# A change to a kernel

A Trainium2 kernel in raw Bass. Each change is traced through the code before it is run; then its result is given, and at the end why.

## The inputs

From the reference program:

~~~python
kernel_name = 'mk_lm_tower_d2_tok_ids1024_r4_16020e'
~~~

The reference program's inputs, by name, type and shape:

~~~text
x: int32 [16, 256]
L0_tok_W_E: float32 [50257, 256]
L0_attn_ln1_g: float32 [256]
L0_attn_ln1_b: float32 [256]
L0_attn_ln2_g: float32 [256]
L0_attn_ln2_b: float32 [256]
L0_attn_Wr: float32 [256, 256]
L0_attn_Ww: float32 [256, 256]
L0_attn_Wk: float32 [256, 256]
L0_attn_Wv: float32 [256, 256]
L0_attn_Wo: float32 [256, 256]
L0_attn_time_decay: float32 [256]
L0_attn_time_first: float32 [256]
L0_attn_Wkey: float32 [1024, 256]
L0_attn_Wval: float32 [256, 1024]
L0_attn_Wrec: float32 [256, 256]
L0_ffn_W1: float32 [8, 256, 1024]
L0_ffn_b1: float32 [8, 1024]
L0_ffn_W2: float32 [8, 1024, 256]
L0_ffn_b2: float32 [8, 256]
L0_ffn_Wr: float32 [256, 8]
L0_ffn_br: float32 [8]
L1_attn_Wk: float32 [256, 256]
L1_attn_Wr: float32 [256, 256]
L1_attn_Wo: float32 [256, 256]
L1_attn_time_decay: float32 [256]
L1_attn_time_first: float32 [256]
L1_ffn_n1_w: float32 [256]
L1_ffn_n2_w: float32 [256]
L1_ffn_wq: float32 [256, 256]
L1_ffn_wk: float32 [256, 256]
L1_ffn_wv: float32 [256, 256]
L1_ffn_wo: float32 [256, 256]
L1_ffn_qn_w: float32 [16]
L1_ffn_kn_w: float32 [16]
L1_ffn_gate_w: float32 [4, 256]
L1_ffn_e0_up: float32 [512, 256]
L1_ffn_e0_down: float32 [256, 512]
L1_ffn_e1_w1: float32 [512, 256]
L1_ffn_e1_w2: float32 [512, 256]
L1_ffn_e1_down: float32 [256, 512]
L1_ffn_e2_l1: float32 [512, 256]
L1_ffn_e2_l2: float32 [512, 512]
L1_ffn_e2_l3: float32 [512, 512]
L1_ffn_e2_l4: float32 [256, 512]
L1_ffn_e3_down: float32 [256, 256]
L1_ffn_e3_up: float32 [512, 256]
L1_ffn_e3_out: float32 [256, 512]
~~~

## The kernel

This version passes the check below. Parts that the changes do not touch are left out, as marked.

~~~python
import concourse.bass as bass
from concourse import mybir
from contextlib import ExitStack
F32 = mybir.dt.float32
BF16 = mybir.dt.bfloat16
I32 = mybir.dt.int32
U32 = mybir.dt.uint32
ALU = mybir.AluOpType
ACT = mybir.ActivationFunctionType
AX = mybir.AxisListType
P = 128
BATCH, SEQ, D = 16, 256, 256
N = BATCH * SEQ
KC = D // P
TT = 512
EPS1 = 1.1920929e-07
TILES = N // TT
# ... lines 18 to 22 left out
F0 = 1024
OFF_A = {}
_at = 0
for _name, _k, _n in (("Ww", D, D), ("Wk", D, D), ("Wv", D, D), ("Wr", D, D), ("Wo", D, D),
                      ("Wrec", D, D), ("Wkey", D, F0), ("Wval", F0, D)):
# ... lines 28 to 33 left out
HEADS, HD = 16, 16
ZERO = 64
DZ = D - ZERO
E1, HID = 4, 512
OFF_C = {}
_at = 0
for _name, _k, _n in (("Wk", D, D), ("Wr", D, D), ("Wo", D, D),
                      ("wqk", D, 2 * D), ("wv", D, D), ("wo", D, DZ),
                      ("e0_up", D, HID), ("e0_down", HID, DZ),
                      ("e1_w1", D, HID), ("e1_w2", D, HID), ("e1_down", HID, DZ),
                      ("e2_l1", D, HID), ("e2_l2", HID, HID), ("e2_l3", HID, HID), ("e2_l4", HID, DZ),
                      ("e3_down", D, D), ("e3_up", D, HID), ("e3_out", HID, DZ)):
# ... lines 46 to 48 left out
PIECES = E0 * TILES
PIECE_E, PIECE_C = COLS_E // TILES, COLS_C // PIECES
# ... lines 51 to 59 left out
class Steps:
    def __init__(self, eng, count):
        self.eng, self.count = eng, count
    def begin(self, t):
        self.t, self.n = t, 0
    def done(self, ins):
        ins.then_inc(self.count.sem, 1)
        self.n += 1
    def settle(self):
        self.eng.wait_ge(self.count.sem, self.count.at(self.t, self.n))
    def end(self):
        assert self.n == self.count.per, (self.n, self.count.per)
class Chip:
    pass
def phase_load(nc, c):
    CH = 1024
    NCH = COLS_A // CH
    with ExitStack() as x:
        stage = x.enter_context(nc.sbuf_tensor("stage_a", [P, NCH, CH], F32))
# ... lines 79 to 87 left out
        def _(sp):
            for dst, src in ((c.tok, c.i["tok"]), (c.vec, c.i["vec"]), (c.b1, c.i["b1"]),
# ... lines 90 to 93 left out
            for k in range(NCH):
                sp.dma_start(stage[:, k, :], c.i["WA"][:, k * CH:(k + 1) * CH]).then_inc(s_w[k], 16)
            sp.wait_ge(s_v, 8 * 16)
        @block.scalar
        def _(act):
            act.wait_ge(s_v, 8 * 16)
            act.activation(c.dec[:, 0:4], c.vec[:, VEC["decay0"]:VEC["decay0"] + 4], ACT.Exp).then_inc(s_d, 1)
            for k in range(NCH):
                act.wait_ge(s_w[k], 16)
                act.activation(c.WA_hi[:, k * CH:(k + 1) * CH], stage[:, k, :], ACT.Copy).then_inc(s_hi, 1)
        @block.vector
        def _(dve):
# ... lines 106 to 116 left out
            for w, rest, parts in zip(c.rw, c.rw_rest, c.rw3):
                dve.tensor_copy(parts[:, 0, :], w[:, :]).then_inc(s_p, 1)
            for n, (w, rest, parts) in enumerate(zip(c.rw, c.rw_rest, c.rw3)):
                dve.wait_ge(s_p, 2)
                dve.tensor_tensor(rest[:, :], w[:, :], parts[:, 0, :], ALU.subtract).then_inc(s_p, 1)
            for n, (w, rest, parts) in enumerate(zip(c.rw, c.rw_rest, c.rw3)):
                dve.wait_ge(s_p, 4)
                dve.tensor_copy(parts[:, 1, :], rest[:, :]).then_inc(s_p, 1)
            for n, (w, rest, parts) in enumerate(zip(c.rw, c.rw_rest, c.rw3)):
                dve.wait_ge(s_p, 6)
                dve.tensor_tensor(parts[:, 2, :], rest[:, :], parts[:, 1, :], ALU.subtract).then_inc(s_p, 1)
            for k in range(NCH):
                dve.wait_ge(s_hi, k + 1)
                dve.tensor_tensor(c.WA_lo[:, k * CH:(k + 1) * CH], stage[:, k, :],
# ... lines 131 to 150 left out
ORDER_A = "ag c0 bx b0 d0 b1 c1 b2 c2 z0 c3 z1 a0 c4 an c5 c6 a1".split()
def phase_a(nc, c):
    KA, KF, KB = 5, 14, 20
    with ExitStack() as x:
        def sb(name, shape, dt=F32):
            return x.enter_context(nc.sbuf_tensor("a_" + name, shape, dt))
        def count(name, per):
            return Count(x.enter_context(nc.semaphore("a_" + name)), per)
        fb = [x.enter_context(nc.psum_tensor(f"a_front{k}", [P, TT], F32)) for k in range(4)]
        bb = [x.enter_context(nc.psum_tensor(f"a_back{k}", [P, TT], F32)) for k in range(4)]
        emb, h0, x1, xn = (sb(n, [P, SUB * D]) for n in ("emb", "h0", "x1", "xn"))
        fst, bst = sb("fst", [P, SUB, 6]), sb("bst", [P, SUB, 6])
        fmv, bmv = sb("fmv", [P, SUB, 2]), sb("bmv", [P, SUB, 2])
        frs, brs = sb("frs", [P, 6, SUB]), sb("brs", [P, 2, SUB])
# ... lines 165 to 176 left out
        f_var, f_rstd = count("f_var", 1), count("f_rstd", 1)
        b_var, b_rstd = count("b_var", 2), count("b_rstd", 2)
        f_pool, b_pool = count("f_pool", 6), count("b_pool", 2)
        xn_ready, xnT = count("xn_ready", 1), count("xnT", KC)
# ... lines 181 to 191 left out
        a_steps, f_steps, b_steps = count("a_steps", KA), count("f_steps", KF), count("b_steps", KB)
        W = {n: (o, w) for n, (o, w) in OFF_A.items()}
        def wslice(part, name, kc, lo, n):
            o, w = W[name]
            return part[:, o + kc * w + lo:o + kc * w + lo + n]
        def braid(*stages):
            for o in ORDER_A:
                for stage in stages:
                    if o in stage:
                        stage[o]()
        def run(eng, A, B, C, D):
            braid(A(0))
            braid(A(1), B(0))
            braid(A(2), B(1), C(0))
            with eng.Fori(1, TILES - 2) as t:
                braid(A(t + 2), B(t + 1), C(t), D(t - 1))
            braid(B(TILES - 1), C(TILES - 2), D(TILES - 3))
            braid(C(TILES - 1), D(TILES - 2))
            braid(D(TILES - 1))
        block = x.enter_context(nc.Block())
        @block.gpsimd
        def _(pool):
# ... lines 214 to 223 left out
            def stage_a(t):
# ... lines 225 to 239 left out
                def a0():
                    v, a, r1, b_, d_, r2 = (fmv[:, :, 1],) + tuple(frs[:, k, :] for k in range(5))
                    steps = ((a, v, c.eps[:, 0:SUB], ALU.add), (r1, a, c.eps[:, 4:4 + SUB], ALU.pow),
                             (b_, r1, r1, ALU.mult), (d_, b_, v, ALU.mult), (a, d_, c.eps[:, 0:SUB], ALU.add))
                    pool.wait_ge(f_var.sem, f_var.at(t))
# ... lines 245 to 249 left out
                    pool.tensor_tensor(frs[:, 5, :], r1, r2, ALU.mult).then_inc(f_rstd.sem, 1)
# ... lines 251 to 262 left out
            def stage_c(t):
                def b0():
                    rstd(bmv, brs, b_var, b_rstd, b_pool, t, 0)
                def b1():
# ... lines 267 to 279 left out
                return {"c0": b0, "c1": b1, "c2": low(0, 1), "c3": low(2, 3), "c4": low(4, 5), "c5": low(6, 7), "c6": b6}
            run(pool, stage_a, stage_b, stage_c, lambda t: {})
        @block.scalar
        def _(act):
# ... lines 284 to 299 left out
            def stage_b(t):
# ... lines 301 to 316 left out
                return {"b0": exps(0), "b1": exps(1), "z0": fz(0), "z1": fz(1)}
            def stage_c(t):
                def b1():
                    affine(bb[2:4], yf, yhi, VEC["ln2_g"], VEC["ln2_b"], xn2T, y_hi, y_lo, t)
                def relus(*ks):
                    def f():
                        if ks[0] == 0:
                            for j in range(2):
                                act.wait_ge(rec_ps.sem, rec_ps.at(t, j + 1))
                                act.activation(tr2[:, j * TT:(j + 1) * TT], bb[j][:, :], ACT.Tanh,
                                               scale=0.5).then_inc(tr2_ready.sem, 1)
                        for k in ks:
                            act.wait_ge(up_ps.sem, up_ps.at(t, k + 1))
                            act.wait_ge(sq_ready.sem, sq_ready.at(t, max(k - 1, 0)))
                            act.activation(u[:, k % 2, :], bb[2 + k % 2][:, :], ACT.Relu).then_inc(u_ready.sem, 1)
# ... lines 332 to 336 left out
                return {"c1": b1, "c2": relus(0, 1), "c3": relus(2, 3), "c4": relus(4, 5), "c5": relus(6, 7)}
            def stage_d(t):
                def b7():
                    for k in range(KC):
                        act.wait_ge(xmT.sem, xmT.at(t, k + 1))
                        act.activation(c.xT_hi[:, bass.ds(t * TT + k * N, TT)], bb[2 + k][:, :],
# ... lines 343 to 346 left out
        def _(dve):
            SA, F, S = Steps(dve, a_steps), Steps(dve, f_steps), Steps(dve, b_steps)
            def norm(S, src, dst, st, mv, rs, var, rstd, t, n, ready=None):
                S.settle()
                for s in range(SUB):
                    S.done(dve.bn_stats(st[:, s, :], src[:, s * D:(s + 1) * D]))
                S.settle()
                S.done(dve.tensor_copy(c.scr[:, 0:1], c.scr[:, 1:2]))
                for s in range(SUB):
                    i = dve.bn_aggr(mv[:, s, :], st[:, s, :])
                i.then_inc(var.sem, 1)
                dve.wait_ge(rstd.sem, rstd.at(t, n + 1))
                for s in range(SUB):
                    i = dve.tensor_scalar(dst[:, s * D:(s + 1) * D], src[:, s * D:(s + 1) * D], mv[:, s, 0:1],
                                          rs[:, 1, s:s + 1], ALU.subtract, ALU.mult)
                    if ready is None or s < SUB - 1:
                        S.done(i)
                if ready is not None:
                    i.then_inc(ready.sem, 1)
            def stage_a(t):
                def a0():
                    SA.begin(t)
# ... lines 369 to 372 left out
                    for s in range(SUB):
                        SA.done(dve.bn_stats(fst[:, s, :], h0[:, s * D:(s + 1) * D]))
                    SA.settle()
                    SA.done(dve.tensor_copy(c.scr[:, 0:1], c.scr[:, 1:2]))
                    for s in range(SUB):
                        i = dve.bn_aggr(fmv[:, s, :], fst[:, s, :])
                    i.then_inc(f_var.sem, 1)
                    SA.end()
                def an():
                    dve.wait_ge(f_rstd.sem, f_rstd.at(t))
                    for s in range(SUB):
                        i = dve.tensor_scalar(xn[:, s * D:(s + 1) * D], h0[:, s * D:(s + 1) * D], fmv[:, s, 0:1],
                                              frs[:, 5, s:s + 1], ALU.subtract, ALU.mult)
                    i.then_inc(xn_ready.sem, 1)
                return {"a0": a0, "an": an}
            def stage_b(t):
                def bx():
                    F.begin(t)
                    dve.wait_ge(x2_ready.sem, x2_ready.at(t, 0))
                    for s in range(SUB):
                        dve.tensor_scalar(x1[:, s * D:(s + 1) * D], h0[:, s * D:(s + 1) * D], fmv[:, s, 0:1],
                                          frs[:, 1, s:s + 1], ALU.subtract, ALU.mult).then_inc(x1_ready.sem, 1)
# ... lines 395 to 415 left out
                def fz(k):
                    def f():
# ... lines 418 to 425 left out
                        if k == KC - 1:
                            F.end()
                    return f
                return {"bx": bx, "b0": recur(0), "b1": recur(1), "z0": fz(0), "z1": fz(1)}
            def stage_c(t):
                def b0():
                    S.begin(t)
                    dve.wait_ge(x1_ready.sem, x1_ready.at(t))
                    for j in range(2):
                        q = slice(j * TT, (j + 1) * TT)
                        dve.wait_ge(o_ps.sem, o_ps.at(t, j + 1))
                        dve.tensor_tensor(x2[:, q], x1[:, q], bb[j][:, :], ALU.add).then_inc(x2_ready.sem, 1)
                    dve.wait_ge(x2_ready.sem, x2_ready.at(t))
                    norm(S, x2, xn2, bst, bmv, brs, b_var, b_rstd, t, 0, xn2_ready)
                def b6():
                    dve.wait_ge(tr2_ready.sem, tr2_ready.at(t))
                    dve.wait_ge(val_ps.sem, val_ps.at(t))
                    for j in range(2):
                        q = slice(j * TT, (j + 1) * TT)
                        dve.scalar_tensor_tensor(mix[:, q], tr2[:, q], 1.0, bb[j][:, :], ALU.add,
# ... lines 446 to 452 left out
                    norm(S, hs, mix, bst, bmv, brs, b_var, b_rstd, t, 1, xm_ready)
                    S.done(dve.tensor_copy(c.h[:, bass.ds(t * SUB * D, SUB * D)], hs[:, :]))
                    S.end()
                return {"c0": b0, "c6": b6}
            def stage_d(t):
                def b7():
                    for k in range(KC):
                        at = bass.ds(t * TT + k * N, TT)
                        dve.wait_ge(xm_hi.sem, xm_hi.at(t, k + 1))
                        dve.tensor_tensor(c.xT_lo[:, at], bb[2 + k][:, :], c.xT_hi[:, at],
# ... lines 463 to 466 left out
        def _(pe):
# ... lines 468 to 488 left out
            def stage_a(t):
                def a1():
                    pe.wait_ge(xn_ready.sem, xn_ready.at(t))
                    pe.wait_ge(tr_ready.sem, tr_ready.at(t, 0))
                    transposes(xn, fb, xnT)
                return {"a1": a1}
            def stage_b(t):
                def f2():
# ... lines 497 to 513 left out
                return {"b0": f2, "b1": f3, "b2": f4}
            def stage_c(t):
                def b0():
# ... lines 517 to 519 left out
                    for s in range(SUB):
                        m = token_major(bb[s // 2][:, (s % 2) * D:(s % 2 + 1) * D], "Wo", s, zhi, zlo)
                        if s % 2:
                            m.then_inc(o_ps.sem, 1)
                def b1():
                    pe.wait_ge(xn2_ready.sem, xn2_ready.at(t))
                    pe.wait_ge(xm_lo.sem, xm_lo.at(t, 0))
                    transposes(xn2, bb[2:4], xn2T)
                def up(k):
                    if k >= 2:
                        pe.wait_ge(u_ready.sem, u_ready.at(t, k - 1))
                    feature_major(bb[2 + k % 2], "Wkey", k, yhi, ylo, up_ps, None, None)
                def down(k):
# ... lines 533 to 537 left out
                    for s in range(SUB):
                        for j, (wp, xp) in enumerate(((c.WA_hi, khi), (c.WA_lo, khi), (c.WA_hi, klo))):
                            m = pe.matmul(bb[s // 2][:, (s % 2) * D:(s % 2 + 1) * D], xp[:, k, s * P:(s + 1) * P],
# ... lines 541 to 545 left out
                def b2():
# ... lines 547 to 549 left out
                    for s in range(SUB):
                        m = token_major(bb[s // 2][:, (s % 2) * D:(s % 2 + 1) * D], "Wrec", s, yhi, ylo)
# ... lines 552 to 565 left out
                return {"c0": b0, "c1": b1, "c2": b2, "c3": pairs(0), "c4": pairs(2), "c5": pairs(4), "c6": b6}
            def stage_d(t):
                def b7():
                    pe.wait_ge(xm_ready.sem, xm_ready.at(t))
                    pe.wait_ge(u_ready.sem, u_ready.at(t))
                    transposes(mix, bb[2:4], xmT)
                return {"d0": b7}
            run(pe, stage_a, stage_b, stage_c, stage_d)
def phase_b(nc, c):
    with ExitStack() as x:
        def sb(name, shape, dt=F32):
            return x.enter_context(nc.sbuf_tensor("b_" + name, shape, dt))
        def count(name, per, base=0):
            return Count(x.enter_context(nc.semaphore("b_" + name)), per, base)
# ... lines 580 to 582 left out
        stage = [sb(f"stage{j}", [P, PIECE_E + PIECE_C]) for j in range(2)]
        b1 = [sb(f"b1_{p}", [P, HC0]) for p in range(2)]
        f = sb("f", [P, 4, TT])
        b2 = sb("b2", [P, E0 * D])
        rb = x.enter_context(nc.psum_tensor("b_logits", [P, TILES * SUB * E0], F32))
        lg, ex, sel, m8 = (f[:, j, 0:TILES * SUB * 8].rearrange("p (s e) -> p s e", e=8) for j in range(4))
        rsum = sb("rsum", [P, 2, TILES * SUB])
        lg_ps, lg_shift, lg_exp, w_ready, b2_in = (count(n, 1) for n in ("lg_ps", "lg_shift", "lg_exp", "w_ready", "b2_in"))
        r_steps = count("r_steps", TILES * SUB + 6)
# ... lines 592 to 598 left out
        def run(eng, step, begin=None):
            def expert(e, par, more):
                if begin:
                    begin(e, par)
                with eng.Fori(0, TILES // 2) as tp:
                    for j in range(2):
                        step(e, par, tp, j, more)
            with eng.Fori(0, E0 // 2 - 1) as pair:
# ... lines 607 to 612 left out
        def _(sp):
            sp.dma_start(b2[:, :], c.i["b2"].partition_broadcast(P)).then_inc(b2_in.sem, 16)
            for p in range(TILES):
                if p >= 2:
                    sp.wait_ge(w_lo.sem, p - 1)
                sp.dma_start(stage[p % 2][:, :], c.i["WP"][p, :, :]).then_inc(landed[p % 2].sem, 16)
            def step(e, par, tp, j, more):
                if more:
                    g = e * TILES + tp * 2 + (TILES + j)
                    sp.wait_ge(w_lo.sem, g - 1)
                    sp.dma_start(stage[j][:, :], c.i["WP"][bass.ds(g, 1), :, :].rearrange("g p n -> (g p) n")
# ... lines 624 to 626 left out
        def _(act):
            def high(buf, j, piece, piece_c):
                act.activation(c.WC_hi[:, bass.ds(piece_c * PIECE_C, PIECE_C)], stage[j][:, PIECE_E:], ACT.Copy)
                act.activation(buf[:, bass.ds(piece * PIECE_E, PIECE_E)], stage[j][:, 0:PIECE_E],
                               ACT.Copy).then_inc(w_hi.sem, 1)
            for p in range(TILES):
# ... lines 633 to 637 left out
            def step(e, par, tp, j, more):
                g = e * TILES + tp * 2 + j
                for k in range(HC0):
# ... lines 641 to 644 left out
                    if k == HC0 - 1 and more:
                        act.wait_ge(landed[j].sem, (e * (TILES // 2) + tp + (TILES // 2 + 1)) * 16)
                    act.activation(f[:, k % 4, :], ub[k % 4][:, :], ACT.Gelu, bias=b1[par][:, k:k + 1])
                    act.activation(ghi[:, k, :], ub[k % 4][:, :], ACT.Gelu,
                                   bias=b1[par][:, k:k + 1]).then_inc(g_hi.sem, 1)
                if more:
                    high(W_hi[1 - par], j, tp * 2 + j, g + TILES)
            run(act, step)
        @block.vector
        def _(dve):
            def low(hi, lo, j, piece, piece_c):
                q = bass.ds(piece_c * PIECE_C, PIECE_C)
                dve.tensor_tensor(c.WC_lo[:, q], stage[j][:, PIECE_E:], c.WC_hi[:, q], ALU.subtract)
                q = bass.ds(piece * PIECE_E, PIECE_E)
                dve.tensor_tensor(lo[:, q], stage[j][:, 0:PIECE_E], hi[:, q], ALU.subtract).then_inc(w_lo.sem, 1)
            dve.memset(c.scr[:, 0:1], 0.0).then_inc(g_lo.sem, 1)
            dve.memset(c.scr[:, 1:2], 0.0).then_inc(out_used.sem, 1)
            R = Steps(dve, r_steps)
            R.begin(0)
            dve.wait_ge(lg_ps.sem, 1)
            R.done(dve.tensor_tensor(lg[:, :, :], rb[:, :].rearrange("p (s e) -> p s e", e=E0),
                                     c.br[:, :].unsqueeze(1).to_broadcast([P, TILES * SUB, E0]), ALU.add))
            R.settle()
            for s in range(TILES * SUB):
                R.done(dve.max(m8[:, s, :], lg[:, s, :]))
            R.settle()
            R.done(dve.tensor_tensor(sel[:, :, :], lg[:, :, :], m8[:, :, 1:2].to_broadcast([P, TILES * SUB, E0]),
                                     ALU.is_ge))
            R.settle()
            dve.tensor_tensor(lg[:, :, :], lg[:, :, :], m8[:, :, 0:1].to_broadcast([P, TILES * SUB, E0]),
# ... lines 675 to 684 left out
            R.done(dve.tensor_tensor(c.w0[:, :].rearrange("p (s e) -> p s e", e=E0), sel[:, :, :],
                                     rsum[:, 1, :].unsqueeze(2).to_broadcast([P, TILES * SUB, E0]), ALU.mult))
            R.settle()
            R.end()
            for p in range(1, TILES):
# ... lines 690 to 692 left out
            def begin(e, par):
                dve.tensor_copy(b1[par][:, :], c.b1[:, bass.ds(e * HC0, HC0)]).then_inc(b1_ready.sem, 1)
            def step(e, par, tp, j, more):
                g = e * TILES + tp * 2 + j
# ... lines 697 to 700 left out
                if more:
                    dve.wait_ge(w_hi.sem, g + (TILES + 1))
                    low(W_hi[1 - par], W_lo[1 - par], j, tp * 2 + j, g + TILES)
# ... lines 704 to 716 left out
            run(dve, step, begin)
        @block.tensor
        def _(pe):
            for s in range(TILES * SUB):
# ... lines 721 to 725 left out
            def step(e, par, tp, j, more):
                g = e * TILES + tp * 2 + j
# ... lines 728 to 748 left out
                pe.wait_ge(w_lo.sem, (e + 1) * TILES)
# ... lines 750 to 756 left out
            run(pe, step)
def heads_order(b, fill):
    steps = []
    for h in range(HEADS):
        steps.append("S%d" % (b * HEADS + h))
        if h >= 2:
            steps.append("V%d" % (b * HEADS + h - 2))
        if h in fill:
# ... lines 765 to 776 stand in the diff
        def sb(name, shape, dt=F32):
            return x.enter_context(nc.sbuf_tensor("c_" + name, shape, dt))
        def count(name, per):
            return Count(x.enter_context(nc.semaphore("c_" + name)), per)
        fb = [x.enter_context(nc.psum_tensor(f"c_front{k}", [P, TT], F32)) for k in range(4)]
        bb = [x.enter_context(nc.psum_tensor(f"c_back{k}", [P, TT], F32)) for k in range(4)]
        room = [c.xT_hi[:, :].bitcast(F32), c.xT_lo[:, :].bitcast(F32)]
        at = [0, 0]
        def reuse(n, which):
# ... lines 786 to 788 left out
        h2 = sb("h2", [P, SUB * D])
        xn = sb("xn", [P, SUB * D])
        fst, fmv, frs = sb("fst", [P, SUB, 6]), sb("fmv", [P, SUB, 2]), sb("frs", [P, 5, SUB])
# ... lines 792 to 821 left out
        hid_hi = [sb(f"hid_hi{n}", [P, HID // P, TT], BF16) for n in range(3)]
        hid_lo = [sb(f"hid_lo{n}", [P, HID // P, TT], BF16) for n in range(3)]
        g = sb("g", [P, 2, TT])
        sl, sl2 = sb("sl", [P, TT]), sb("sl2", [P, TT])
# ... lines 826 to 829 left out
        f_var, f_rstd, f_pool = count("f_var", 2), count("f_rstd", 2), count("f_pool", 6)
        b_var, b_rstd, b_pool = count("b_var", 1), count("b_rstd", 1), count("b_pool", 3)
        xn_ready, xnT, x_hi, x_lo = count("xn_ready", 3), count("xnT", 3 * KC), count("x_hi", 3 * KC), count("x_lo", 3 * KC)
        k_ps, r_ps, kv_ready, tr_ready = (count(n, KC) for n in ("k_ps", "r_ps", "kv_ready", "tr_ready"))
        arg_ready, exp_ready, z_ready, z_hi, z_lo = (count(n, KC) for n in ("arg_ready", "exp_ready", "z_ready", "z_hi", "z_lo"))
        o_ps, h2_ready = count("o_ps", 2), count("h2_ready", 2)
        qk_ps, v_ps, qk_sq, v_hi, v_lo, ss_ready, q_rstd, _, q_stack, k_stack = (
            count(n, SUB * m) for n, m in (("qk_ps", 1), ("v_ps", 1), ("qk_sq", 1), ("v_hi", 1), ("v_lo", 1),
                                           ("ss_ready", 1), ("q_rstd", 1), ("q_pool", 0), ("q_stack", 1), ("k_stack", 1)))
        qkT_ps, qkT_ready = count("qkT_ps", 2 * SUB), count("qkT_ready", 2 * SUB)
        S_ps, mx_ready = count("S_ps", 12 * SEQS), count("mx_ready", 12 * SEQS)
        np_ready, negT_ps, negT_ready = (count(n, SEQS) for n in ("np_ready", "negT_ps", "negT_ready"))
        P_ps, p_f, p_hi, p_lo, pv_ps = (count(n, HEADS * SEQS) for n in ("P_ps", "p_f", "p_hi", "p_lo", "pv_ps"))
        ou_ready = count("ou_ready", 2 * SEQS)
# ... lines 844 to 850 stand in the diff
        for n, (name, src, ks_, dst, cs) in enumerate((
                ("e2_l1", None, KC, 0, HC), ("e0_up", None, KC, 2, HC), ("e2_l2", 0, HC, 1, HC),
                ("e2_l3", 1, HC, 0, HC), ("e3_down", None, KC, 2, KC), ("e3_up", 2, KC, 1, HC))):
            UPS[name] = (src, ks_, dst, cs)
        WORK = [("up", "e2_l1"), ("up", "e0_up"), ("up", "e2_l2"), ("down", "e0_down", 0, 2),
                ("up", "e2_l3"), ("up", "e3_down"), ("up", "e3_up"), ("down", "e2_l4", 2, 0),
                ("gated", None), ("down", "e3_out", 3, 1), ("down", "e1_down", 1, 0)]
        first_up, first_hid, first_down, nu, nh, nd = {}, {}, {}, 0, 0, 0
        hid_of = {}
        for w in WORK:
# ... lines 861 to 863 left out
            elif w[0] == "gated":
                first_up["e1"], first_hid["e1"] = nu, nh
                nu, nh = nu + 2 * HC, nh + HC
# ... lines 867 to 869 left out
        NU, NH, ND = nu, nh, nd
# ... lines 871 to 874 left out
        gate_th, gate_sl = count("gate_th", HC), count("gate_sl", HC)
        hi_ready, lo_ready = count("hi_ready", NH), count("lo_ready", NH)
        down_ps, down_used = count("down_ps", ND), count("down_used", ND * SUB)
        CHUNKS = [(w, k) for w in WORK for k in range(UPS[w[1]][3] if w[0] == "up" else HC)]
# ... lines 879 to 886 left out
                    steps["w%d" % n] = lambda w=w, k=k: down(*w[1:], k)
            return steps
        order = ORDER_C.split()
        assert sum(int(o) for o in order if o.isdigit()) == len(CHUNKS), len(CHUNKS)
        ORDER, n = [], 0
        for o in order:
            if o.isdigit():
                ORDER += ["w%d" % (n + j) for j in range(int(o))]
# ... lines 895 to 911 stand in the diff
            return [8 * ((n - 8) // 2) + n % 2 + 2 * j for j in range(4)]
        def W(part, name, k, lo, n):
            o, w = OFF_C[name]
            return part[:, o + k * w + lo:o + k * w + lo + n]
        block = x.enter_context(nc.Block())
        @block.sync
        def _(sp):
            with sp.Fori(0, TILES) as t:
# ... lines 920 to 923 left out
            sp.wait_ge(stored.sem, 16 * TILES)
        @block.gpsimd
        def _(pool):
# ... lines 927 to 939 left out
            def front(t):
                def both_norms():
                    v, a, r1, b_, d_, r2 = (fmv[:, :, 1],) + tuple(frs[:, k, :] for k in range(5))
                    steps = ((a, v, c.eps[:, 0:SUB], ALU.add), (r1, a, c.eps[:, 4:4 + SUB], ALU.pow),
                             (b_, r1, r1, ALU.mult), (d_, b_, v, ALU.mult), (a, d_, c.eps[:, 8:8 + SUB], ALU.add))
                    pool.wait_ge(f_var.sem, f_var.at(t, 2))
                    for k, (o, p_, q, op) in enumerate(steps):
                        pool.tensor_tensor(o, p_, q, op).then_inc(f_pool.sem, 1)
                        pool.wait_ge(f_pool.sem, f_pool.at(t, k + 2))
                    pool.tensor_tensor(r2, a, c.eps[:, 4:4 + SUB], ALU.pow).then_inc(f_rstd.sem, 1)
                def low(n):
                    def f():
                        for k in range(KC):
                            pool.wait_ge(x_hi.sem, x_hi.at(t, n * KC + k + 1))
                            pool.tensor_tensor(xlo[:, k, :], xf[:, k, :], xhi[:, k, :],
                                               ALU.subtract).then_inc(x_lo.sem, 1)
                    return f
                def qnorm(s):
                    def f():
                        pool.wait_ge(ss_ready.sem, ss_ready.at(t, s + 1))
                        if s >= 2 or not isinstance(t, int) or t > 0:
                            pool.wait_ge(k_stack.sem, k_stack.at(t, s - 1))
                        pool.tensor_tensor(qrs[:, s % 2, :], ms[:, s % 2, :],
                                           c.eps[:, 4:5].to_broadcast([P, 2 * HEADS]), ALU.pow).then_inc(q_rstd.sem, 1)
                    return f
                def low_weights(n):
                    def f():
                        pool.wait_ge(p_hi.sem, p_hi.at(t, n + 1))
                        pool.tensor_tensor(pl[:, n % PB, :], pf[:, n % PB, :], ph[:, n % PB, :],
                                           ALU.subtract).then_inc(p_lo.sem, 1)
                    return f
                return {"f0": lambda: rstd(fmv, frs, f_var, f_rstd, f_pool, t, 0, 0, True), "f1": low(0),
                        "f5": both_norms, "f6": low(1), "f13": low(2), **{"Q%d" % s: qnorm(s) for s in range(SUB)},
                        **{"S%d" % n: low_weights(n) for n in range(SEQS * HEADS)}}
            def back(t):
                def low(h, dst, k):
                    pool.wait_ge(hi_ready.sem, hi_ready.at(t, h + 1))
                    pool.tensor_tensor(hid_lo[dst][:, k, :], g[:, h % 2, :], hid_hi[dst][:, k, :],
                                       ALU.subtract).then_inc(lo_ready.sem, 1)
                def b1():
                    for k in range(KC):
                        pool.wait_ge(y_hi.sem, y_hi.at(t, k + 1))
                        pool.tensor_tensor(ylo[:, k, :], yf[:, k, :], yhi[:, k, :], ALU.subtract).then_inc(y_lo.sem, 1)
                return {"b0": lambda: rstd(bmv, brs, b_var, b_rstd, b_pool, t, 0, 0, False), "b1": b1,
                        **chunks(up=lambda name, k: low(first_hid[name] + k, UPS[name][2], k),
                                 gated=lambda k: low(first_hid["e1"] + k, 0, k))}
            run(pool, front, back)
        @block.scalar
        def _(act):
# ... lines 989 to 995 left out
            def front(t):
# ... lines 997 to 1012 left out
                def f2():
# ... lines 1014 to 1061 left out
                return {"f1": split(0, None), "f2": f2, "R0": exps(0), "Z0": zsplit(0), "R1": exps(1), "Z1": zsplit(1),
                        "f6": split(1, VEC["n1_w"]), "f13": split(2, None),
# ... lines 1064 to 1066 left out
            def back(t):
                def b1():
                    halves(bb[2:4], yf, yhi, VEC["n2_w"], ynT, y_hi, y_lo, t, 0, 0)
                    act.wait_ge(lg_shift.sem, lg_shift.at(t))
                    act.activation(pr[:, :, :], lg[:, :, :], ACT.Exp).then_inc(lg_exp.sem, 1)
                def gelu(name, k):
                    u, h, dst = first_up[name] + k, first_hid[name] + k, UPS[name][2]
                    act.wait_ge(up_ps.sem, up_ps.at(t, u + 1))
                    act.wait_ge(lo_ready.sem, lo_ready.at(t, max(h - 1, 0)))
                    act.activation(g[:, h % 2, :], bb[2 + u % 2][:, :], ACT.Gelu)
                    act.activation(hid_hi[dst][:, k, :], bb[2 + u % 2][:, :], ACT.Gelu).then_inc(hi_ready.sem, 1)
                def gated(k):
                    u, h = first_up["e1"] + 2 * k, first_hid["e1"] + k
                    act.wait_ge(up_ps.sem, up_ps.at(t, u + 1))
                    act.activation(sl[:, :], bb[2][:, :], ACT.Tanh, scale=0.5).then_inc(gate_th.sem, 1)
                    act.wait_ge(gate_sl.sem, gate_sl.at(t, k + 1))
                    act.activation(hid_hi[0][:, k, :], g[:, h % 2, :], ACT.Copy).then_inc(hi_ready.sem, 1)
                return {"b1": b1, **chunks(up=gelu, gated=gated)}
# ... lines 1085 to 1091 stand in the diff
                    S.done(dve.bn_stats(st[:, s, :], src[:, s * D:(s + 1) * D]))
                S.settle()
                S.done(dve.tensor_copy(c.scr[:, 0:1], c.scr[:, 1:2]))
                for s in range(SUB):
                    i = dve.bn_aggr(mv[:, s, :], st[:, s, :])
                i.then_inc(var.sem, 1)
                dve.wait_ge(rstd.sem, rstd.at(t, n + 1))
                if own is not None:
                    for s in range(SUB):
                        q = slice(s * D, (s + 1) * D)
                        i = dve.tensor_scalar(src[:, q], src[:, q], mv[:, s, 0:1], rs[:, 1, s:s + 1],
                                              ALU.subtract, ALU.mult)
                    S.done(i)
                    S.settle()
                    rs = own
                for s in range(SUB):
                    a = (mv[:, s, 0:1], rs[:, 1, s:s + 1], ALU.subtract, ALU.mult) if centred else \
                        (rs[:, 1, s:s + 1], None, ALU.mult)
                    i = dve.tensor_scalar(dst[:, s * D:(s + 1) * D], src[:, s * D:(s + 1) * D], *a)
                i.then_inc(ready.sem, 1)
# ... lines 1112 to 1114 left out
            dve.memset(vh[:, :, :, HD:VW], 1.0).then_inc(set_up.sem, 1)
            dve.memset(qs[:, :, 3 * HD:], 0.0).then_inc(set_up.sem, 1)
            dve.memset(ks[:, :, 3 * HD:], 0.0).then_inc(set_up.sem, 1)
            dve.memset(below[:, :, :], 0.0).then_inc(set_up.sem, 1)
            dve.memset(nstack[:, :, :], 0.0).then_inc(set_up.sem, 1)
            dve.wait_ge(set_up.sem, 8)
            for e in range(1, E1):
                dve.memset(below[:, e, 0:e], 1.0).then_inc(set_up.sem, 1)
            dve.wait_ge(set_up.sem, 8 + E1 - 1)
# ... lines 1124 to 1139 stand in the diff
                                                          kk[:, k, b * SEQ:(b + 1) * SEQ], -1e38, ALU.add, ALU.max))
                        F.settle()
                        before, now, K = pp[:, :, 0:SEQ], pp[:, :, 1:], seqs(kk[:, k, :])
                        F.done(dve.scalar_tensor_tensor(seqs(T[:, 0, :]), before, w, now, ALU.add, ALU.subtract))
                        F.done(dve.tensor_tensor(seqs(T[:, 1, :]), K, now, ALU.subtract))
                        F.done(dve.scalar_tensor_tensor(seqs(T[:, 4, :]), K, u, before, ALU.add, ALU.max))
                        F.settle()
                        F.done(dve.tensor_tensor(seqs(T[:, 2, :]), before, seqs(T[:, 4, :]), ALU.subtract))
# ... lines 1148 to 1183 left out
                def f5():
                    for j in range(2):
                        q = slice(j * TT, (j + 1) * TT)
                        dve.wait_ge(o_ps.sem, o_ps.at(t, j + 1))
                        dve.tensor_tensor(h2[:, q], h2[:, q], fb[2 + j][:, :], ALU.add).then_inc(h2_ready.sem, 1)
                    dve.wait_ge(h2_ready.sem, h2_ready.at(t))
                    dve.tensor_copy(c.scr[:, 0:1], c.scr[:, 1:2])
                    F.done(dve.tensor_copy(c.h[:, here], h2[:, :]))
                    norm(F, h2, xn, fst, fmv, frs, f_var, f_rstd, t, 1, False, xn_ready, frs[:, 3:5, :])
# ... lines 1193 to 1206 left out
                def stack(s):
                    def f():
# ... lines 1209 to 1213 left out
                        for j in range(2):
                            part = heads[:, j * HEADS:(j + 1) * HEADS, :]
                            F.done(dve.tensor_tensor(part, part, c.qkw2[:, j * HD:(j + 1) * HD].unsqueeze(1)
# ... lines 1217 to 1260 left out
                def output(b):
                    def f():
# ... lines 1263 to 1265 left out
                        for q in range(2):
                            o = xn[:, (2 * b + q) * D:(2 * b + q + 1) * D].rearrange("p (h d) -> p h d", h=HEADS)
# ... lines 1268 to 1271 left out
                        if b == SEQS - 1:
                            i.then_inc(xn_ready.sem, 1)
                    return f
                def f13():
                    for j in range(2):
                        dve.wait_ge(ao_ps.sem, ao_ps.at(t, j + 1))
                        q = h2[:, j * TT:(j + 1) * TT].rearrange("p (s d) -> p s d", s=2)[:, :, ZERO:]
# ... lines 1279 to 1281 left out
                    dve.tensor_tensor(c.h[:, here], c.h[:, here], h2[:, :], ALU.add).then_inc(h3_ready.sem, 1)
                    F.end()
                return {"f0": f0, "A0": recur_args(0), "R0": recur(0), "Z0": z_low(0), "A1": recur_args(1),
                        "R1": recur(1), "Z1": z_low(1), "f5": f5, "f13": f13,
# ... lines 1286 to 1288 left out
            def back(t):
                def b0():
                    B.begin(t)
                    dve.wait_ge(h3_ready.sem, h3_ready.at(t))
                    norm(B, h2, yn, bst, bmv, brs, b_var, b_rstd, t, 0, False, yn_ready)
                def b1():
                    dve.wait_ge(lg_ps.sem, lg_ps.at(t))
                    dve.tensor_copy(pr[:, :, :], bb[0][:, 0:SUB * E1].rearrange("p (s e) -> p s e", s=SUB)
# ... lines 1297 to 1330 left out
                    B.done(dve.tensor_reduce(lg[:, :, :], gt[:, :, :, :], AX.X, ALU.add))
                    B.settle()
                    B.done(dve.scalar_tensor_tensor(wt[:, :, :], lg[:, :, :], 2.0, pr[:, :, :], ALU.is_lt, ALU.mult))
                    B.settle()
                    B.done(dve.tensor_reduce(r1[:, 0, :], wt[:, :, :], AX.X, ALU.add))
                    B.settle()
                    B.done(dve.tensor_scalar(r1[:, 1, :], r1[:, 0, :], 1e-8, None, ALU.add))
                    B.settle()
                    B.done(dve.reciprocal(r1[:, 3, :], r1[:, 1, :]))
# ... lines 1340 to 1354 stand in the diff
                    d = first_down[name]
                    dve.wait_ge(down_ps.sem, down_ps.at(t, d + 1))
                    dve.wait_ge(down_used.sem, down_used.at(t, d * SUB))
                    for s in range(SUB):
                        q = bass.ds((t * SUB + s) * D + ZERO, DZ)
# ... lines 1360 to 1367 stand in the diff
        def _(pe):
            PARTS = ((0, 0), (1, 0), (0, 1))
            WC = (c.WC_hi, c.WC_lo)
            def feature_major(bank, name, e, xs, kc=KC, lo_wait=None):
                for j, (wp, xp) in enumerate(PARTS):
                    if j == 2 and lo_wait is not None:
                        pe.wait_ge(*lo_wait)
                    for k in range(kc):
                        m = pe.matmul(bank[:, :], W(WC[wp], name, k, e * P, P), xs[xp][:, k, :],
# ... lines 1377 to 1391 left out
            def front(t):
                def f1():
                    pe.wait_ge(xn_ready.sem, xn_ready.at(t, 1))
                    pe.wait_ge(x_hi.sem, x_hi.at(t, 0))
                    transposes(xn, fb, xnT)
                def f2():
# ... lines 1398 to 1403 left out
                def f5():
# ... lines 1405 to 1411 left out
                def f6():
                    pe.wait_ge(xn_ready.sem, xn_ready.at(t, 2))
                    transposes(xn, fb, xnT)
# ... lines 1415 to 1512 left out
                def f13():
                    pe.wait_ge(xn_ready.sem, xn_ready.at(t, 3))
                    transposes(xn, fb, xnT)
# ... lines 1516 to 1521 left out
                return {"f1": f1, "f2": f2, "f5": f5, "f6": f6, "f13": f13,
# ... lines 1523 to 1526 left out
            def back(t):
                def b1():
                    pe.wait_ge(yn_ready.sem, yn_ready.at(t))
                    pe.wait_ge(gate_sl.sem, gate_sl.at(t, 0))
                    transposes(yn, bb[2:4], ynT)
# ... lines 1532 to 1534 left out
                    for s in range(SUB):
                        for n, (xp, p, k) in enumerate((xp, p, k) for xp, ps in ((yhi, 3), (ylo, 2))
                                                       for p in range(ps) for k in range(KC)):
                            m = pe.matmul(bb[0][:, s * E1:(s + 1) * E1], xp[:, k, s * P:(s + 1) * P],
# ... lines 1539 to 1546 left out
                def up(name, k):
# ... lines 1548 to 1555 left out
                    feature_major(bb[2 + u % 2], name, k, xs, kc).then_inc(up_ps.sem, 1)
                def gated(k):
                    for j, name in enumerate(("e1_w1", "e1_w2")):
                        u = first_up["e1"] + 2 * k + j
                        free(u)
                        feature_major(bb[2 + u % 2], name, k, (yhi, ylo)).then_inc(up_ps.sem, 1)
                def down(name, e, src, k):
# ... lines 1563 to 1570 left out
                    for s in range(SUB):
                        for j, (wp, xp) in enumerate(PARTS):
                            xs = (hid_hi[src], hid_lo[src])[xp]
                            m = pe.matmul(bb[s // 2][:, (s % 2) * D:(s % 2) * D + DZ], xs[:, k, s * P:(s + 1) * P],
                                          W(WC[wp], name, k, 0, DZ), start=(k == 0 and j == 0 and s % 2 == 0),
                                          stop=(k == HC - 1 and j == 2), skip_group_check=True)
                    if k == HC - 1:
                        m.then_inc(down_ps.sem, 1)
                return {"b1": b1, **chunks(up=up, gated=gated, down=down)}
            run(pe, front, back)
def program(nc, ins, out, upto="c"):
    c = Chip()
    c.i = ins
    with ExitStack() as x:
        def sb(name, shape, dt=F32):
            return x.enter_context(nc.sbuf_tensor(name, shape, dt))
        c.h = sb("h", [P, TILES * SUB * D])
        c.w0 = sb("w0", [P, TILES * SUB * E0])
        c.vec, c.dec = sb("vec", [P, NVEC]), sb("dec", [P, 6])
        c.b1, c.br = sb("b1", [P, E0 * HC0]), sb("br", [P, E0])
# ... lines 1591 to 1597 left out
        with ExitStack() as a:
            def sa(name, shape, dt=F32):
                return a.enter_context(nc.sbuf_tensor(name, shape, dt))
            c.tok, c.idx, c.zero_i = sa("tok_s", [P, TILES * SUB], I32), sa("idx", [P, SUB], I32), sa("zero_i", [P, SUB], I32)
# ... lines 1602 to 1629 left out
def layout(inputs):
    import numpy as np
    g = {k: np.asarray(v) for k, v in inputs.items()}
    a = {}
    a["tok"] = np.ascontiguousarray(g["x"].reshape(TILES * SUB, P).T)
# ... lines 1635 to 1640 left out
    a["b1"] = np.ascontiguousarray(g["L0_ffn_b1"].reshape(E0 * HC0, P).T)
# ... lines 1642 to 1648 left out
    w0 = w0.reshape(E0, P, TILES, PIECE_E).transpose(0, 2, 1, 3).reshape(PIECES, P, PIECE_E)
# ... lines 1650 to 1660 left out
    return {k: np.ascontiguousarray(v) for k, v in a.items()}
def kernel(**inputs):
# ... lines 1663 to 1666 left out
    ins = {n: nc.dram_tensor(f"in_{n}", list(a.shape), mybir.dt.from_np(a.dtype), kind="ExternalInput").ap()
           for n, a in arrays.items()}
    out = nc.dram_tensor("out", [N, D], F32, kind="ExternalOutput").ap()
    program(nc, ins, out)
    r = _run(nc, [{f"in_{n}": a for n, a in arrays.items()}], core_ids=[0])
    return r.results[0]["out"].reshape(BATCH, SEQ, D)
~~~

## The check

Each version is built for the chip and then run in the instruction-level simulator with its race detector on. The run must end, and the outputs must be finite and agree with the reference within bounds. A version can fail by a data race, a semaphore race, a deadlock, NaN or inf, wrong values, a read of memory that it has not written, or a refusal by the build. The simulator fills memory that was never written with NaN and refuses most reads of bytes that still belong to an earlier tile.

## Change 1, to the kernel above

~~~diff
--- before.py
+++ after.py
@@ -765,12 +765,12 @@
             steps.append(str(fill[h]))
     return " ".join(steps + ["V%d" % (b * HEADS + h) for h in (HEADS - 2, HEADS - 1)])
 ORDER_C = " ".join((
-    "b0 f0 b1 f1 1 f2 A0 3 R0 A1 4 Z0 R1 4 Z1 f5 6 f6 1 Q0 Q1 4 K0 T0 2 K1 T1 1 M0 N0",
+    "1 f2 A0 3 R0 A1 4 Z0 R1 4 Z1 f5 6 f6 1 Q0 Q1 4 K0 T0 2 K1 T1 1 M0 N0",
     heads_order(0, {3: 1, 7: 1, 11: 1, 15: 1}), "O0",
     "Q2 Q3 2 K2 T2 2 K3 T3 M1 N1",
-    heads_order(1, {1: 1, 3: 1, 5: 1, 7: 1, 9: 1, 11: 1, 13: 1, 15: 1}), "O1 f13"))
+    heads_order(1, {9: 1, 15: 1}), "O1 2 f13 b0 3 f0 1 b1 f1"))
 def phase_c(nc, c, out):
-    KF, KB = 94, 28
+    KF, KB = 88, 24
     PB = 4
     VW = HD + 1
     with ExitStack() as x:
@@ -844,7 +844,8 @@
         ao_ps, h3_ready = count("ao_ps", 2), count("h3_ready", 1)
         yn_ready, ynT, y_hi, y_lo = count("yn_ready", 1), count("ynT", KC), count("y_hi", KC), count("y_lo", KC)
         lg_ps, lg_ready, lg_shift, lg_exp = (count(n, 1) for n in ("lg_ps", "lg_ready", "lg_shift", "lg_exp"))
-        f_steps, b_steps = count("f_steps", KF), count("b_steps", KB)
+        f0_steps, f_steps, b_steps, g_steps = (count(n, m) for n, m in (("f0_steps", 6), ("f_steps", KF),
+                                                                        ("b_steps", KB), ("g_steps", HID // P)))
         stored, set_up = count("stored", 16), count("set_up", 1)
         HC = HID // P
         UPS = {}
@@ -895,17 +896,27 @@
                 n += int(o)
             else:
                 ORDER.append(o)
-        def braid(front, back):
+        def braid(*stages):
             for o in ORDER:
-                for part in (front, back):
-                    if o in part:
-                        part[o]()
+                for stage in stages:
+                    if o in stage:
+                        stage[o]()
         def run(eng, front, back):
-            braid(front(0), {})
-            braid(front(1), back(0))
-            with eng.Fori(1, TILES - 1) as t:
-                braid(front(t + 1), back(t))
-            braid({}, back(TILES - 1))
+            def first(t):
+                return {o: f for o, f in front(t).items() if o in ("f0", "f1")}
+            def rest(t):
+                return {o: f for o, f in front(t).items() if o not in ("f0", "f1")}
+            def router(t):
+                return {o: f for o, f in back(t).items() if o in ("b0", "b1")}
+            def experts(t):
+                return {o: f for o, f in back(t).items() if o not in ("b0", "b1")}
+            braid(first(0))
+            braid(rest(0), router(0), first(1))
+            braid(experts(0), rest(1), router(1), first(2))
+            with eng.Fori(1, TILES - 2) as t:
+                braid(experts(t), rest(t + 1), router(t + 1), first(t + 2))
+            braid(experts(TILES - 2), rest(TILES - 1), router(TILES - 1))
+            braid(experts(TILES - 1))
         def group(n):
             if n < 8:
                 return [4 * (n // 2) + n % 2 + 2 * j for j in range(2)]
@@ -1085,7 +1096,7 @@
             run(act, front, back)
         @block.vector
         def _(dve):
-            F, B = Steps(dve, f_steps), Steps(dve, b_steps)
+            F0, F, B, G = (Steps(dve, q) for q in (f0_steps, f_steps, b_steps, g_steps))
             def norm(S, src, dst, st, mv, rs, var, rstd, t, n, centred, ready, own=None):
                 S.settle()
                 for s in range(SUB):
@@ -1124,16 +1135,19 @@
             def front(t):
                 here = bass.ds(t * SUB * D, SUB * D)
                 def f0():
-                    F.begin(t)
+                    F0.begin(t)
                     dve.wait_ge(yn_ready.sem, yn_ready.at(t, 0))
                     dve.tensor_copy(c.scr[:, 0:1], c.scr[:, 1:2])
-                    F.done(dve.tensor_copy(h2[:, :], c.h[:, here]))
-                    norm(F, h2, xn, fst, fmv, frs, f_var, f_rstd, t, 0, True, xn_ready)
+                    F0.done(dve.tensor_copy(h2[:, :], c.h[:, here]))
+                    norm(F0, h2, xn, fst, fmv, frs, f_var, f_rstd, t, 0, True, xn_ready)
+                    F0.end()
                 def seqs(a, n=SEQ):
                     return a.rearrange("p (b n) -> p b n", b=SEQS)
                 def recur_args(k):
                     def f():
                         w, u = c.dec[:, 4 + k:5 + k], c.vec[:, VEC["first1"] + k:VEC["first1"] + k + 1]
+                        if k == 0:
+                            F.begin(t)
                         dve.wait_ge(kv_ready.sem, kv_ready.at(t, k + 1))
                         for b in range(SEQS):
                             F.done(dve.tensor_tensor_scan(pp[:, b, 1:], w.to_broadcast([P, SEQ]),
@@ -1340,15 +1354,20 @@
                     B.settle()
                     B.done(dve.tensor_tensor(wt[:, :, :], wt[:, :, :], over(3), ALU.mult))
                     B.settle()
+                    B.end()
                 def gated(k):
                     h, u = first_hid["e1"] + k, first_up["e1"] + 2 * k
+                    if k == 0:
+                        G.begin(t)
                     dve.wait_ge(gate_th.sem, gate_th.at(t, k + 1))
-                    B.done(dve.scalar_tensor_tensor(sl2[:, :], sl[:, :], 1.0, bb[2][:, :], ALU.add, ALU.mult))
-                    B.settle()
+                    G.done(dve.scalar_tensor_tensor(sl2[:, :], sl[:, :], 1.0, bb[2][:, :], ALU.add, ALU.mult))
+                    G.settle()
                     dve.wait_ge(up_ps.sem, up_ps.at(t, u + 2))
                     dve.wait_ge(lo_ready.sem, lo_ready.at(t, h - 1))
                     dve.scalar_tensor_tensor(g[:, h % 2, :], sl2[:, :], 0.5, bb[3][:, :], ALU.mult,
                                              ALU.mult).then_inc(gate_sl.sem, 1)
+                    if k == HC - 1:
+                        G.end()
                 def down(name, e, src, k):
                     if k < HC - 1:
                         return
@@ -1360,8 +1379,6 @@
                         dve.scalar_tensor_tensor(c.h[:, q], bb[s // 2][:, (s % 2) * D:(s % 2) * D + DZ],
                                                  wt[:, s, e:e + 1], c.h[:, q], ALU.mult,
                                                  ALU.add).then_inc(down_used.sem, 1)
-                    if d == ND - 1:
-                        B.end()
                 return {"b0": b0, "b1": b1, **chunks(gated=gated, down=down)}
             run(dve, front, back)
         @block.tensor
~~~

### Trace

1. Hunks in order.
 - ORDER_C is rotated: `b0 f0 b1 f1` moves from the head to the tail, and the chunk fills near the tail move. KF goes 94 to 88, KB 28 to 24.
 - Semaphores `f0_steps` (6) and `g_steps` (HID // P = 4) are new.
 - `braid` takes any number of stages. `run` splits front into first/rest and back into router/experts, with a new prologue, loop range and epilogue.
 - DVE: `f0` uses F0; `F.begin` moves to A0; `B.end` moves to the end of `b1`; `gated` uses G; the old `B.end` in `down` goes.
 - No buffer, bank or operand changes.

2. Chunk count. WORK gives 4 (e2_l1), 4 (e0_up), 4 (e2_l2), 4 (down), 4 (e2_l3), 2 (e3_down), 4 (e3_up), 4 (down), 4 (gated), 4 (e3_out), 4 (e1_down) = 42. The new order has 1+3+4+4+6+1+4+2+1 = 26, plus 4 in the first heads, plus 2+2, plus 2 in the second heads, plus 2+3+1 = 42. The assert holds. Chunks 0 to 33 keep their places; gated is 30 to 33. Chunks 34 and 35 fall at heads 9 and 15 of sequence 1, 36 and 37 after O1, 38 to 40 after b0, and 41 between f0 and b1.

3. Tile coverage, TILES = 4096/512 = 8. The prologue runs first(0); then rest(0), router(0), first(1); then experts(0), rest(1), router(1), first(2). The loop t = 1..5 runs experts(t), rest(t+1), router(t+1), first(t+2): t=1 gives 1,2,2,3; t=3 gives 3,4,4,5; t=5 gives 5,6,6,7. The epilogue runs experts(6), rest(7), router(7), then experts(7). Each part of each tile runs exactly once. Since `run` is shared by Pool, ACT, DVE and PE, every queue takes the same order.

4. Step counters. f0 does one `F0.done` for the h2 copy, four `bn_stats`, one scr copy: 6. With `own=None` and a ready count, the phase C norm adds none afterwards. 94 - 6 = 88. `gated` does one done per k: 4, and 28 - 4 = 24. `down` has no `B.done` in its printed body, so the rest of B lies in b0 and b1. `G.begin` at k == 0 and `G.end` at k == HC - 1 both occur. The asserts hold.

5. Could a B step of tile t+1 mix with one of tile t? b0(t+1) now precedes chunks 38 to 41 of tile t. Those chunks are `down`, which waits on `down_ps` and `down_used` only. B.begin(t+1) comes after B.end of tile t, so B waits go from t*24 to (t+1)*24 without overlap. For tile 1, B settles start at 24, and tile 0 has contributed all 24.

6. Does the split lose a wait that F.settle once gave to f0's results? The h2 copy is settled by F0 before `bn_stats`, and stats are settled before `bn_aggr`; both were waited under F before. The later readers of xn, fmv and frs go through `xn_ready`, `f_var` and `f_rstd`. The final scr copy has no later `F0.settle`, and the F waits that follow are on increments of later DVE instructions; both versions already carry an uncounted scr copy in f0. F.begin at A0 precedes the first printed `F.done` after f0, namely the scan. Counts at tile t begin at t*88.

7. h2 and yn. The tail order on DVE is f13(t+1), b0(t+1), f0(t+2). b0 waits `h3_ready.at(t+1)` and reads h2 into yn. f0(t+2) waits `yn_ready.at(t+2, 0)` = t+2, which is met by b0 of tiles 0..t+1. Trip t=1: f0(3) needs 3, and b0(0), b0(1), b0(2) have been issued. For first(0) the value is 0, and first(1) needs 1, supplied by router(0) earlier in that braid. The overwrite of h2 therefore follows its last read, and no wait points forward.

8. xn and the front banks. f0(t+2) overwrites xn that PE transposed in f13(t+1). DVE f13 waits on `ao_ps`, whose matmuls stand behind those transposes on PE; the Trainium skill's TensorE page says matmuls start and complete in program order. PE f1 waits `xn_ready.at(t,1)` and `x_hi.at(t,0)`, as before. Front order f0, f1, f2 ... f13 is preserved through the rotation.

9. Back banks bb[2:4] and yhi/ylo. PE b1(t+1) waits `gate_sl.at(t+1, 0)` = 4(t+1), so all gated steps of tile t are done, each after its `up_ps` wait. Chunks 34 to 41 are downs that touch bb[0:2] and hid, not bb[2:4] or yhi/ylo. Transposes of yn therefore cannot meet a live up result, and ACT rewrites yhi only after the last e1_w matmul has read it.

10. Bank bb[0] and wt are the closest new neighbours: chunk 41 of tile t is now followed shortly by b1(t+1). Is the logits matmul into bb[0] held until DVE has read the last down? The wait would stand in the omitted lines between the transposes and the logits loop, so it is not guessed. The previous order also placed b1(t+1) after the last down of t, and the counter form `at(t, 0)` would cover all of tile t. For wt, the down reads and the b1 rewrites are on the same in-order DVE queue, with settled B steps between them. No printed line opens a race.

11. Do chunks 36 and 37 before f13, and 38 to 40 after it, break a down group? The e3_out group is 34 to 37 and e1_down 38 to 41, so f13 falls on the boundary. The f5 residual reads fb[2+j]; the bank that f13 reads is in omitted lines. DVE writes `c.h` in tile t columns at ZERO onward, while f13 writes tile t+1 and f0 reads tile t+2: disjoint.

12. Deadlock. DVE b0 waits for Pool's rstd(b), which stands at the same order token; Pool has no work for down chunks, and earlier lows depend on items placed earlier in ORDER. DVE chunk 41 waits on `down_ps` from PE, which stands before b1 on PE. In router, `lg_shift`, `lg_exp` and `lg_ps` are exchanged as before within b1. No cycle appears.

13. Two more semaphores are harmless: the phase's own list is under a hundred. SBUF and PSUM sizes are unchanged.

14. Weighing: the reorder is a rotation with matching counters, and every changed crossing has a printed wait except bb[0] at b1. The riskiest nearness is f0(t+2) overwriting h2 and xn, closed by `yn_ready.at(t, 0)` and the `ao_ps` wait. The forecast is that it passes, with residual risk in the omitted PE waits.

Verdict before the run: it passes the check (chance of passing: 84 in 100).

### Result

The version passed the check.

## Why change 1 passed

A near version failed with a data race:

~~~text
RaceCondition: Single-core race (core 0)
READ(c_pp) without proper synchronization with prior op WRITE(c_pp) which is DVE instruction #2591, but this READ is only synchronized with DVE instructions through #2590.
[cut]
~~~

From that version to this one (the hunks that bear on the fault; 2 others are left out):

~~~diff
--- before.py
+++ after.py
@@ -771,5 +771,5 @@
     heads_order(1, {9: 1, 15: 1}), "O1 2 f13 b0 3 f0 1 b1 f1"))
 def phase_c(nc, c, out):
-    KF, KB = 94, 28
+    KF, KB = 88, 24
     PB = 4
     VW = HD + 1
@@ -845,5 +845,6 @@
         yn_ready, ynT, y_hi, y_lo = count("yn_ready", 1), count("ynT", KC), count("y_hi", KC), count("y_lo", KC)
         lg_ps, lg_ready, lg_shift, lg_exp = (count(n, 1) for n in ("lg_ps", "lg_ready", "lg_shift", "lg_exp"))
-        f_steps, b_steps = count("f_steps", KF), count("b_steps", KB)
+        f0_steps, f_steps, b_steps, g_steps = (count(n, m) for n, m in (("f0_steps", 6), ("f_steps", KF),
+                                                                        ("b_steps", KB), ("g_steps", HID // P)))
         stored, set_up = count("stored", 16), count("set_up", 1)
         HC = HID // P
@@ -1096,5 +1097,5 @@
         @block.vector
         def _(dve):
-            F, B = Steps(dve, f_steps), Steps(dve, b_steps)
+            F0, F, B, G = (Steps(dve, q) for q in (f0_steps, f_steps, b_steps, g_steps))
             def norm(S, src, dst, st, mv, rs, var, rstd, t, n, centred, ready, own=None):
                 S.settle()
@@ -1135,9 +1136,10 @@
                 here = bass.ds(t * SUB * D, SUB * D)
                 def f0():
-                    F.begin(t)
+                    F0.begin(t)
                     dve.wait_ge(yn_ready.sem, yn_ready.at(t, 0))
                     dve.tensor_copy(c.scr[:, 0:1], c.scr[:, 1:2])
-                    F.done(dve.tensor_copy(h2[:, :], c.h[:, here]))
-                    norm(F, h2, xn, fst, fmv, frs, f_var, f_rstd, t, 0, True, xn_ready)
+                    F0.done(dve.tensor_copy(h2[:, :], c.h[:, here]))
+                    norm(F0, h2, xn, fst, fmv, frs, f_var, f_rstd, t, 0, True, xn_ready)
+                    F0.end()
                 def seqs(a, n=SEQ):
                     return a.rearrange("p (b n) -> p b n", b=SEQS)
@@ -1145,4 +1147,6 @@
                     def f():
                         w, u = c.dec[:, 4 + k:5 + k], c.vec[:, VEC["first1"] + k:VEC["first1"] + k + 1]
+                        if k == 0:
+                            F.begin(t)
                         dve.wait_ge(kv_ready.sem, kv_ready.at(t, k + 1))
                         for b in range(SEQS):
~~~

The weak place is Python state in `Steps`: `begin` sets `self.t`, and `settle` waits for `self.count.at(self.t, self.n)`. The `Fori` body is written once. After the rotation, f0 of tile t+2 stands near the end of one trip and A0 of that tile stands in the next.

In the near version `F.begin(t)` stood in f0. When the body is written, `rest(t + 1)` comes first, and F still holds t = 2 from the prologue's `first(2)`. Its settles therefore become fixed waits for tile 2. They are right on trip t = 1 (tile 2). From trip 2 (tile 3) they are already met and order nothing.

The message fits. It names a READ of c_pp ordered only through #2590, while the write is #2591. The likely pair is a `tensor_tensor_scan` into `pp[:, b, 1:]` and a following read through `before` or `now`.

In this version A0 calls `F.begin(t)` when `k == 0`, inside the same braid as its settles and `F.end()`, so t+1 is the loop's own value. f0 has its own counter F0, begun and ended inside f0. The starting kernel was safe because f0 and A0 stood in one braid with one t. The rule comes from the code. The Trainium skill also says that the DRAIN does not make a same-engine read-after-write safe, so the settle matters.

The trace in hindsight. The forecast was right, but the decisive risk was only brushed. Step 6 notes that "F.begin at A0 precedes the first printed `F.done` after f0". No step asks which t a settle carries when the loop body is written once, so step 4's sums alone would also have cleared the near version's 94.

Step 10 rests on left-out lines for bb[0], and step 11 leaves f13's bank unseen. Step 4 takes B's total of 24 from the old 28. The pass settles the totals, deadlock and these orderings for the simulator; a chip was not run.

To carry over. When a rotation moves part of a stage across the boundary of a loop body that is written once, check that each step counter's `begin`, its settles and its `end` stay in one braid with the same t, besides checking that its total is right.
